# Rescheduling of the base sums, the second normalisation's copies and the last batch's routing across GpSimd, ScalarE, TensorE and VectorE

A Trainium2 kernel in raw Bass, reviewed for correctness before it was run.

## The reference

~~~python
import numpy as np
import jax
import jax.numpy as jnp
def _softmax(x, axis=-1):
    return jax.nn.softmax(x, axis=axis)
def _gelu(x):
    return jax.nn.gelu(x, approximate=True)
def _silu(x):
    return jax.nn.silu(x)
def _sigmoid(x):
    return jax.nn.sigmoid(x)
def _layernorm(x, axis=-1, eps=1e-05):
    m = jnp.mean(x, axis=axis, keepdims=True)
    v = jnp.var(x, axis=axis, keepdims=True)
    return (x - m) / jnp.sqrt(v + eps)
def _scatter_add(tgt, idx, src, axis=0):
    return tgt.at[idx].add(src)
def _segment_sum(src, seg, n):
    return jax.ops.segment_sum(src, seg, n)
kernel_name = 'mk_seq_preln_d1_jaxref_r8_0cb931'
def setup_inputs(seed: int=0):
    np.random.seed(seed)
    _w = jnp.asarray
    def _L0_attn_setup():
        import jax, jax.numpy as jnp
        import numpy as np
        DIM = 128
        STATE = 128
        BATCH, SEQ = (4, 512)
        key = jax.random.key(seed)
        ks = jax.random.split(key, 12)
        s = 1.0 / np.sqrt(DIM)
        s4 = 1.0 / np.sqrt(DIM // 4)
        ss = 1.0 / np.sqrt(STATE)
        inp = {'x': jax.random.normal(ks[0], (BATCH, SEQ, DIM), dtype=jnp.float32), 'W_B': jax.random.uniform(ks[1], (DIM, STATE), minval=-s, maxval=s), 'b_B': jax.random.uniform(ks[2], (STATE,), minval=-s, maxval=s), 'W_C': jax.random.uniform(ks[3], (DIM, STATE), minval=-s, maxval=s), 'b_C': jax.random.uniform(ks[4], (STATE,), minval=-s, maxval=s), 'W_dt1': jax.random.uniform(ks[5], (DIM, DIM // 4), minval=-s, maxval=s), 'b_dt1': jax.random.uniform(ks[6], (DIM // 4,), minval=-s, maxval=s), 'W_dt2': jax.random.uniform(ks[7], (DIM // 4, STATE), minval=-s4, maxval=s4), 'b_dt2': jnp.full((STATE,), -4.0, dtype=jnp.float32), 'omega_base': jax.random.normal(ks[8], (STATE,)) * 0.1, 'D': jnp.ones((DIM,), dtype=jnp.float32), 'W_out': jax.random.uniform(ks[9], (STATE, DIM), minval=-ss, maxval=ss), 'b_out': jax.random.uniform(ks[10], (DIM,), minval=-ss, maxval=ss)}
        return inp
    _L0_attn_in = _L0_attn_setup()
    def _L0_ffn_setup():
        import jax, jax.numpy as jnp
        import numpy as np
        NUM_EXPERTS = 8
        TOP_K = 2
        FIXED_IDX = 0
        D_MODEL = 128
        D_FF = 512
        B, S = (4, 256)
        def _route(flat_x, Wr):
            logits = flat_x @ Wr.T
            probs = jax.nn.softmax(logits.astype(jnp.float32), axis=-1).astype(flat_x.dtype)
            fixed_probs = probs[:, FIXED_IDX:FIXED_IDX + 1]
            remaining = probs[:, 1:]
            other_probs, other_local = jax.lax.top_k(remaining, TOP_K - 1)
            other_idx = other_local + 1
            topk_idx = jnp.concatenate([jnp.full((flat_x.shape[0], 1), FIXED_IDX, dtype=jnp.int32), other_idx], axis=1)
            topk_probs = jnp.concatenate([fixed_probs, other_probs], axis=1)
            topk_probs = topk_probs / jnp.clip(topk_probs.sum(axis=-1, keepdims=True), 1e-09)
            gates = jnp.sum(jax.nn.one_hot(topk_idx, NUM_EXPERTS, dtype=topk_probs.dtype) * topk_probs[..., None], axis=1)
            return gates
        key = jax.random.key(seed)
        ks = jax.random.split(key, 5)
        scale_r = 1.0 / np.sqrt(D_MODEL)
        return {'x': jax.random.normal(ks[0], (B, S, D_MODEL), dtype=jnp.float32), 'Wr': jax.random.normal(ks[1], (NUM_EXPERTS, D_MODEL), dtype=jnp.float32) * scale_r, 'W1': jax.random.normal(ks[2], (NUM_EXPERTS, D_FF, D_MODEL), dtype=jnp.float32) * scale_r, 'W2': jax.random.normal(ks[3], (NUM_EXPERTS, D_MODEL, D_FF), dtype=jnp.float32) * (1.0 / np.sqrt(D_FF)), 'W3': jax.random.normal(ks[4], (NUM_EXPERTS, D_FF, D_MODEL), dtype=jnp.float32) * scale_r}
    _L0_ffn_in = _L0_ffn_setup()
    _d = {'L0_attn_x': _L0_attn_in['x'], 'L0_attn_W_B': _L0_attn_in['W_B'], 'L0_attn_b_B': _L0_attn_in['b_B'], 'L0_attn_W_C': _L0_attn_in['W_C'], 'L0_attn_b_C': _L0_attn_in['b_C'], 'L0_attn_W_dt1': _L0_attn_in['W_dt1'], 'L0_attn_b_dt1': _L0_attn_in['b_dt1'], 'L0_attn_W_dt2': _L0_attn_in['W_dt2'], 'L0_attn_b_dt2': _L0_attn_in['b_dt2'], 'L0_attn_omega_base': _L0_attn_in['omega_base'], 'L0_attn_D': _L0_attn_in['D'], 'L0_attn_W_out': _L0_attn_in['W_out'], 'L0_attn_b_out': _L0_attn_in['b_out'], 'L0_ffn_Wr': _L0_ffn_in['Wr'], 'L0_ffn_W1': _L0_ffn_in['W1'], 'L0_ffn_W2': _L0_ffn_in['W2'], 'L0_ffn_W3': _L0_ffn_in['W3']}
    _x0 = _d['L0_attn_x']
    _d['L0_attn_x'] = jax.random.normal(jax.random.fold_in(jax.random.key(seed), 1), (4, 512, 128), dtype=_x0.dtype)
    del _x0
    return _d
def reference(L0_attn_x, L0_attn_W_B, L0_attn_b_B, L0_attn_W_C, L0_attn_b_C, L0_attn_W_dt1, L0_attn_b_dt1, L0_attn_W_dt2, L0_attn_b_dt2, L0_attn_omega_base, L0_attn_D, L0_attn_W_out, L0_attn_b_out, L0_ffn_Wr, L0_ffn_W1, L0_ffn_W2, L0_ffn_W3):
    def _L0_attn_ref(x, W_B, b_B, W_C, b_C, W_dt1, b_dt1, W_dt2, b_dt2, omega_base, D, W_out, b_out):
        import jax, jax.numpy as jnp
        import numpy as np
        DIM = 128
        STATE = 128
        BATCH, SEQ = (4, 512)
        Bm = x @ W_B + b_B
        Cm = x @ W_C + b_C
        dt = jax.nn.softplus((x @ W_dt1 + b_dt1) @ W_dt2 + b_dt2)
        omega = omega_base * dt
        phi = jnp.cumsum(omega, axis=1)
        content = Bm * x[..., :STATE]
        cphi, sphi = (jnp.cos(phi), jnp.sin(phi))
        memory_real = jnp.cumsum(content * cphi, axis=1)
        memory_imag = jnp.cumsum(content * sphi, axis=1)
        retrieved = Cm * (memory_real * cphi + memory_imag * sphi)
        y = retrieved @ W_out + b_out + D * x
        return y
    def _L0_ffn_ref(x, Wr, W1, W2, W3):
        import jax, jax.numpy as jnp
        import numpy as np
        NUM_EXPERTS = 8
        TOP_K = 2
        FIXED_IDX = 0
        D_MODEL = 128
        D_FF = 512
        B, S = (4, 256)
        def _route(flat_x, Wr):
            logits = flat_x @ Wr.T
            probs = jax.nn.softmax(logits.astype(jnp.float32), axis=-1).astype(flat_x.dtype)
            fixed_probs = probs[:, FIXED_IDX:FIXED_IDX + 1]
            remaining = probs[:, 1:]
            other_probs, other_local = jax.lax.top_k(remaining, TOP_K - 1)
            other_idx = other_local + 1
            topk_idx = jnp.concatenate([jnp.full((flat_x.shape[0], 1), FIXED_IDX, dtype=jnp.int32), other_idx], axis=1)
            topk_probs = jnp.concatenate([fixed_probs, other_probs], axis=1)
            topk_probs = topk_probs / jnp.clip(topk_probs.sum(axis=-1, keepdims=True), 1e-09)
            gates = jnp.sum(jax.nn.one_hot(topk_idx, NUM_EXPERTS, dtype=topk_probs.dtype) * topk_probs[..., None], axis=1)
            return gates
        batch, seq, d_model = x.shape
        flat_x = x.reshape(batch * seq, d_model)
        gates = _route(flat_x, Wr)
        out = jnp.zeros_like(flat_x)
        for e in range(NUM_EXPERTS):
            h = jax.nn.silu(flat_x @ W1[e].T) * (flat_x @ W3[e].T)
            out = out + gates[:, e:e + 1] * (h @ W2[e].T)
        return out.reshape(batch, seq, d_model)
    x = L0_attn_x
    x = x + _L0_attn_ref(_layernorm(x, axis=-1), L0_attn_W_B, L0_attn_b_B, L0_attn_W_C, L0_attn_b_C, L0_attn_W_dt1, L0_attn_b_dt1, L0_attn_W_dt2, L0_attn_b_dt2, L0_attn_omega_base, L0_attn_D, L0_attn_W_out, L0_attn_b_out)
    x = x + _L0_ffn_ref(_layernorm(x, axis=-1), L0_ffn_Wr, L0_ffn_W1, L0_ffn_W2, L0_ffn_W3)
    return x
_drawn_inputs = setup_inputs
def setup_inputs(seed=0):
    import zlib
    import numpy as np
    out = dict(_drawn_inputs(seed))
    spreads = {'L0_attn_b_dt2': (-4.0, 0.2), 'L0_attn_D': (1.0, 0.2)}
    factors = {'L0_attn_W_dt1': 6.366,
     'L0_attn_b_dt1': 6.72,
     'L0_attn_W_dt2': 4.269,
     'L0_attn_b_out': 4.36}
    for name, (base, spread) in spreads.items():
        noise = np.random.default_rng([zlib.crc32(name.encode()), seed]).standard_normal(out[name].shape)
        drawn = base * np.exp(spread * noise) if base else spread * noise
        out[name] = jnp.asarray(drawn.astype(out[name].dtype))
    for name, factor in factors.items():
        out[name] = (out[name] * factor).astype(out[name].dtype)
    return out
~~~

## The kernel before

This version passed the check below.

Parts that the change does not touch are left out, as marked.

~~~python
from contextlib import ExitStack
import math
import numpy as np
import concourse.bass as bass
from concourse import mybir
P = 128
F32 = mybir.dt.float32
F32R = mybir.dt.float32r
BF16 = mybir.dt.bfloat16
I32 = mybir.dt.int32
U32 = mybir.dt.uint32
ALU = mybir.AluOpType
ACT = mybir.ActivationFunctionType
AX = mybir.AxisListType
BATCH, SEQ, DIM, DT_RANK = 4, 512, 128, 32
TOKENS = BATCH * SEQ
NT = TOKENS // P
TB = SEQ // P
EXPERTS, FF = 8, 512
NE = EXPERTS - 1
KF = FF // P
TILES = (TOKENS + NE * (P - 1)) // P
REGION = NT
TAIL = TILES - TOKENS // P
SORTED = NE * REGION + TAIL
ROW = DIM + 2
TOKENS_OFF = 2 * TOKENS
EPS = 1e-5
SET_LN_EXP, SET_SILU_SIN = 6, 18
MAGIC = 1.5 * 2.0 ** 23
ZROWS = 2
TWO_PI = 6.283185
def build(nc, x, rows, w_dt, w_att, w_ff, out, scratch):
    with ExitStack() as ctx:
        def sb(name, shape, dt=F32):
            return ctx.enter_context(nc.sbuf_tensor(name, shape, dt))
        def sem(name):
            return ctx.enter_context(nc.semaphore(name))
        bank = [ctx.enter_context(nc.psum_tensor(f"bank{i}", [P, 512], F32)) for i in range(8)]
# ... lines 40 to 45 left out
        vec = wa[:, 3 * DIM + EXPERTS:]
        w_e0 = sb("w_e0", [P, 3 * FF])
        stage = sb("stage", [P, 2, 3 * FF])
        turn = sb("turn", [P, 1])
        RANKS_AT = TB * EXPERTS
        half_pi = sb("half_pi", [P, 1])
        row = sb("row", [P, 2, DIM])
        ident = sb("ident", [P, P])
        tri = sb("tri", [P, P], BF16)
        ones_bf = sb("ones_bf", [P, P], BF16)
        zrow = sb("zrow", [P, ZROWS * ROW])
        minus_half = sb("minus_half", [P, NT])
        xt = sb("xt", [P, NT, DIM])
        st = sb("st", [P, NT, 6])
        mv = sb("mv", [P, NT, 2])
        rstd, vpe = sb("rstd", [P, NT]), sb("vpe", [P, NT])
        xn = sb("xn", [P, NT, DIM])
        xnD = sb("xnD", [P, 2, TB, DIM])
        spare = sb("spare", [P, 1])
        xnT = sb("xnT", [P, TOKENS])
        one = sb("one", [P, SEQ])
        x2 = xt
        xn2 = sb("xn2", [P, TB, DIM])
        xn2T = xn[:].rearrange("p j d -> p (j d)")
        xn2S = sb("xn2S", [P, SEQ])
        pay = sb("pay", [P, NT, ROW])
        sil = sb("sil", [P, 2, FF])
        hT0 = sb("hT0", [P, KF, SEQ])
        y0T = sb("y0T", [P, SEQ])
        y0 = xnT[:].rearrange("p (j d) -> p j d", d=DIM)
        ex = sb("ex", [P, NT, EXPERTS + 1])
        eq, pos3 = sb("eq", [P, TB, NE]), sb("pos3", [P, TB, NE])
        oh = sb("oh", [P, NT, NE], BF16)
        seen = sb("seen", [P, NE], BF16)
        seen_b = sb("seen_b", [P, NE])
        mx8, mx7, mn = sb("mx8", [P, TB]), sb("mx7", [P, TB]), sb("mn", [P, TB])
        zs, pr, gs = sb("zs", [P, TB]), sb("pr", [P, TB, 2]), sb("gs", [P, TB])
# ... lines 83 to 94 left out
        SPLIT = 2 * 3 * FF
        HELD = 5
        with ExitStack() as early:
            def eb(name, shape, dt=F32):
                return early.enter_context(nc.sbuf_tensor(name, shape, dt))
# ... lines 100 to 139 left out
        s_out = sem("s_out")
        def batch(t, b):
            return t[:, bass.ds(b * SEQ, SEQ)]
        def tiles(t, b):
            return t[:, bass.ds(b * TB, TB), :]
        def hold(eng):
            eng.wait_ge(c_id, 1)
        scr_tiles = scratch.rearrange("(t p) c -> t p c", p=P)
# ... lines 148 to 150 left out
        def _(sp):
            for b in range(BATCH):
                sp.dma_start(xt[:, b * TB:(b + 1) * TB, :],
                             x[b * SEQ:(b + 1) * SEQ, :].rearrange("(j p) d -> p j d", p=P)).then_inc(s_xb[b], 16)
            sp.dma_start(row[:], rows.partition_broadcast(P)).then_inc(s_v, 16)
            sp.wait_ge(s_w, 16)
            sp.dma_start(w_e0[:], w_ff[:, 0:3 * FF]).then_inc(s_e0, 16)
# ... lines 158 to 162 left out
            sp.dma_start(scratch.rearrange("(p t c) d -> p t (c d)", p=P, c=ZROWS),
                         zrow[:].rearrange("p (o c) -> p o c", o=1).to_broadcast([P, SORTED // ZROWS, ZROWS * ROW])).then_inc(s_zero, 16)
            for e in range(3, EXPERTS):
                sp.wait_ge(w_lo, e - 2)
# ... lines 167 to 172 left out
            for t in range(2):
                load_tile(t, t)
            sp.wait_ge(base_out, BATCH)
            sp.dma_start(out.rearrange("(j p) d -> p j d", p=P), y0).then_inc(s_base, 16)
            with sp.Fori(1, TILES // 2) as i:
                for q in range(2):
                    t = 2 * i + q
# ... lines 180 to 184 left out
        def _(pool):
            pool.memset(ident[:], 0.0).then_inc(c_ones, 1)
            pool.memset(ones_bf[:], 1.0).then_inc(c_ones, 1)
            pool.memset(minus_half[:], -0.5).then_inc(c_ones, 1)
            pool.memset(one[:], 1.0).then_inc(c_ones, 1)
            pool.wait_ge(c_ones, 4)
            pool.affine_select(out=ident[:], in_=ident[:], compare_op=ALU.not_equal, fill=1.0, base=0,
                               pattern=[[-1, P]], channel_multiplier=1).then_inc(c_id, 1)
            pool.affine_select(out=tri[:], in_=ones_bf[:], compare_op=ALU.is_ge, fill=0.0, base=-1,
                               pattern=[[1, P]], channel_multiplier=-1).then_inc(c_pool, 1)
            pool.memset(half_pi[:], math.pi / 2).then_inc(c_pool, 1)
            pool.memset(zrow[:], 0.0).then_inc(zeros_set, 1)
            for b in range(BATCH):
                of = slice(b * TB, (b + 1) * TB)
                pool.wait_ge(ln1_var, b + 1)
                pool.tensor_tensor(rstd[:, of], vpe[:, of], minus_half[:, of], ALU.pow).then_inc(ln1_rstd, 1)
            pool.iota(eidx[:], pattern=[[0, TB], [1, NE]], base=0, channel_multiplier=0,
                      allow_small_or_imprecise_dtypes=True).then_inc(c_pool, 1)
            pool.iota(starts[:], pattern=[[REGION, NE]], base=0, channel_multiplier=0,
                      allow_small_or_imprecise_dtypes=True).then_inc(c_pool, 1)
            pool.iota(tno[:], pattern=[[1, TILES], [0, NE]], base=0, channel_multiplier=0,
                      allow_small_or_imprecise_dtypes=True).then_inc(c_pool, 1)
            pool.iota(pay[:, :, DIM + 1:DIM + 2], pattern=[[P, NT], [0, 1]], base=-TOKENS_OFF, channel_multiplier=1,
                      allow_small_or_imprecise_dtypes=True).then_inc(tok_set, 1)
            pool.wait_ge(c_pool, 5)
            pool.tensor_copy(seen[:], starts[:]).then_inc(seen_set, 1)
            pool.tensor_scalar(magic_starts[:], starts[:], MAGIC, None, ALU.add).then_inc(seen_set, 1)
            pool.wait_ge(s_v, 16)
            pool.wait_ge(xn_ready, BATCH)
            with pool.Fori(0, BATCH // 2) as i:
                for q in range(2):
                    b = 2 * i + q
                    pool.tensor_tensor(xnD[:, q, :, :], tiles(xn, b), row[:, 0:1, :].to_broadcast([P, TB, DIM]), ALU.mult).then_inc(pstep, 1)
                    flat = tiles(xt, b)
                    pool.tensor_tensor(flat, flat, row[:, 1:2, :].to_broadcast([P, TB, DIM]), ALU.add).then_inc(pstep, 1)
                    pool.wait_ge(pstep, 2 * b + 2)
                    pool.tensor_tensor(spare[:], minus_half[:, 0:1], minus_half[:, 0:1], ALU.mult)
                    pool.tensor_tensor(flat, flat, xnD[:, q, :, :], ALU.add).then_inc(base_done, 1)
            def low_parts(e):
                pool.wait_ge(w_hi, e)
                pool.tensor_tensor(wx[:, e - 1, 1, :], stage[:, (e - 1) % 2, :],
                                   wx[:, e - 1, 0, :].bitcast(F32), ALU.subtract).then_inc(w_lo, 1)
            def sort_rows(b):
                pool.wait_ge(pay_gate, b + 1)
                pool.wait_ge(pay_done, b + 1)
                pool.wait_ge(pos_ready, b + 1)
                for j in range(b * TB, (b + 1) * TB):
                    pool.indirect_dma_start(scratch, bass.IndirectOffsetOnAxis(pos_i[:, j:j + 1], 0),
                                            pay[:, j, :], None).then_inc(s_sort, 16)
            def turned_contents(b):
                pool.wait_ge(cont_done, b + 1)
                pool.wait_ge(sin_done, b + 1)
                if b:
                    pool.wait_ge(mi_done, b)
                    pool.wait_ge(ret_done, b)
                pool.tensor_tensor(csn[:], batch(cont, b), sn[:], ALU.mult).then_inc(csn_done, 1)
                pool.wait_ge(cos_done, b + 1)
                pool.tensor_tensor(cc[:], batch(cont, b), cs[:], ALU.mult).then_inc(cc_done, 1)
            def retrieved_sin(b):
                pool.wait_ge(mi_done, b + 1)
                pool.tensor_tensor(mis[:], mi[:], sn[:], ALU.mult).then_inc(mis_done, 1)
            turned_contents(0)
            retrieved_sin(0)
            low_parts(1)
            turned_contents(1)
            for b, experts in enumerate(((2, 3), (4,), (5,), (6, 7))):
                pool.wait_ge(ln2_var, b + 1)
                pool.tensor_tensor(rstd[:, 0:TB], vpe[:, 0:TB], minus_half[:, 0:TB], ALU.pow).then_inc(ln2_rstd, 1)
                if b == 1:
                    pool.wait_ge(tok_set, 1)
                    pool.wait_ge(s_zero, 16)
                if b == 0:
                    retrieved_sin(1)
                elif b + 1 < BATCH:
                    turned_contents(b + 1)
                    retrieved_sin(b + 1)
                if b:
                    sort_rows(b - 1)
                for e in experts:
                    low_parts(e)
            sort_rows(BATCH - 1)
            pool.wait_ge(s_base, 16)
            for t in range(TILES):
                pool.wait_ge(dtok, t + 1)
                pool.wait_ge(dy, t + 1)
                pool.indirect_dma_start(out, bass.IndirectOffsetOnAxis(ytok[:, t:t + 1], 0),
                                        ys[:, t * DIM:(t + 1) * DIM], None, bounds_check=TOKENS - 1,
                                        oob_is_err=False, compute_op=ALU.add).then_inc(s_out, 16)
            pool.wait_ge(s_out, 16 * TILES)
        @block.scalar
        def _(act):
            act.dma_start(wd[:], w_dt).then_inc(s_wd, 16)
            act.dma_start(wa[:], w_att).then_inc(s_w, 16)
            def load_table(which):
                act.add_instruction(mybir.InstLoadActFuncSet(
                    name=nc.get_next_instruction_name(), act_func_set_id=which, ins=[], outs=[]))
            load_table(SET_LN_EXP)
            act.wait_ge(wdt_mm, 1)
            act.activation(wdt[:], bank[6][:, 0:DIM], ACT.Copy).then_inc(wdt_sb, 1)
            def keep_turned(b):
                act.wait_ge(xn_T, b + 1)
                act.activation(batch(xnT, b), bank[4 * (b % 2)][:], ACT.Copy).then_inc(xnT_ready, 1)
            def softplus(b):
                act.wait_ge(dt_mm, b + 1)
                act.wait_ge(bdt_sb, 1)
                act.activation(r_abs[:], bank[DT_BANK[b]][:], ACT.Abs, bias=bdt[:, 0:1]).then_inc(abs_done, 1)
                act.wait_ge(abs_done, b + 1)
                act.activation(batch(r_log, b), r_abs[:], ACT.Exp, scale=-1.0).then_inc(exp_done, 1)
                act.wait_ge(exp_done, b + 1)
                act.activation(batch(r_log, b), batch(r_log, b), ACT.Ln, bias=1.0).then_inc(log_done, 1)
            keep_turned(0)
            keep_turned(1)
            softplus(0)
            keep_turned(2)
            softplus(1)
            keep_turned(3)
            softplus(2)
            softplus(3)
            load_table(SET_SILU_SIN)
            def phase(b, first=False):
                act.wait_ge(nf_done, b + 1)
                if not first:
                    act.wait_ge(ret_done, b)
                act.activation(naf[:], nf[:], ACT.Abs).then_inc(naf_done, 1)
                act.activation(sn[:], nf[:], ACT.Sin, scale=-TWO_PI).then_inc(sin_done, 1)
                act.wait_ge(naf_done, b + 1)
                act.activation(cs[:], naf[:], ACT.Sin, scale=-TWO_PI, bias=half_pi[:, 0:1]).then_inc(cos_done, 1)
            def high_parts(e):
                q = (e - 1) % 2
                act.wait_ge(s_st[q], 16 * ((e + 1) // 2))
                act.activation(wx[:, e - 1, 0, :], stage[:, q, :], ACT.Copy).then_inc(w_hi, 1)
            def keep_norm(b, first=False):
                hold(act)
                act.wait_ge(xn2_done, b + 1)
                act.activation(tiles(pay, b)[:, :, 0:DIM], xn2[:], ACT.Copy).then_inc(pay_done, 1)
                hold(act)
                act.wait_ge(xn2_T, b + 1)
                act.activation(batch(xn2T, b), bank[5][:], ACT.Copy).then_inc(xn2T_ready, 1)
                if not first:
                    act.wait_ge(lg_mm, b)
                act.activation(xn2S[:], bank[5][:], ACT.Copy).then_inc(xn2S_ready, 1)
            def silu0(b, k, first=False):
                act.wait_ge(h_mm, KF * b + k + 1)
                if not first or k >= 2:
                    act.wait_ge(h_done, KF * b + k - 1)
                act.activation(sil[:, k % 2, :], bank[2 * (k % 2)][:], ACT.Silu).then_inc(sil_done, 1)
            def keep_y0(b):
                act.wait_ge(down0_mm, KF * (b + 1))
                if b:
                    act.wait_ge(y0_T, b)
                act.activation(y0T[:], bank[DOWN0_BANK[b]][:], ACT.Copy).then_inc(y0T_ready, 1)
            def exponentials(b):
                load_table(SET_LN_EXP)
                act.wait_ge(z_ready, b + 1)
                act.activation(tiles(ex, b), tiles(ex, b), ACT.Exp).then_inc(rt_exp, 1)
                load_table(SET_SILU_SIN)
            act.wait_ge(c_pool, 2)
            phase(0, True)
            high_parts(1)
            high_parts(2)
            phase(1)
            high_parts(3)
            keep_norm(0, True)
            exponentials(0)
            high_parts(4)
            for b in range(1, BATCH):
                if b + 1 < BATCH:
                    phase(b + 1)
                silu0(b - 1, 0, b == 1)
                silu0(b - 1, 1, b == 1)
                keep_norm(b)
                silu0(b - 1, 2, b == 1)
                silu0(b - 1, 3, b == 1)
                exponentials(b)
                keep_y0(b - 1)
                if b + 4 < EXPERTS:
                    high_parts(b + 4)
            for k in range(KF):
                silu0(BATCH - 1, k)
            keep_y0(BATCH - 1)
            def turn_x(t, q, i, first=False):
                hold(act)
                act.wait_ge(xs_T, t + 1)
                act.wait_ge(s_xs[q], 16 * (i + 1))
                if not first:
                    act.wait_ge(dh_mm, t - 1)
                act.activation(xh[:, q, :], bank[5][:, 0:P], ACT.Copy).then_inc(xh_ready, 1)
                act.activation(gt[:, bass.ds(t, 1)], xs[:, q, DIM:DIM + 1], ACT.Copy).then_inc(dgate, 1)
            def high_h(t, q, first=False):
                act.wait_ge(dh_T, t + 1)
                if not first:
                    act.wait_ge(dy_mm, t - 1)
                act.activation(hh[:, q, :], bank[4 + 2 * q][:], ACT.Copy).then_inc(hh_ready, 1)
            def silu(t, q, first=False):
                act.wait_ge(dh1_mm, t + 1)
                if not first:
                    act.wait_ge(dh, t - 1)
                act.activation(sil[:, q, :], bank[2 * q][:], ACT.Silu).then_inc(dsil, 1)
            def keep_y(t, q):
                hold(act)
                act.wait_ge(dy_mm, t + 1)
                act.wait_ge(dgate, t + 1)
                act.activation(ys[:, bass.ds(t * DIM, DIM)], bank[7][:, 0:DIM], ACT.Copy,
                               scale=gt[:, bass.ds(t, 1)]).then_inc(dy, 1)
            turn_x(0, 0, 0, True)
# ... lines 390 to 413 left out
        def _(pe):
# ... lines 415 to 419 left out
            def turn(b):
                pe.wait_ge(xn_ready, b + 1)
                if b >= 2:
                    pe.wait_ge(xnT_ready, b - 1)
# ... lines 424 to 426 left out
            def project_dt(b):
                pe.wait_ge(xnT_ready, b + 1)
                mm(bank[DT_BANK[b]][:], wdt[:], batch(xnT, b), start=True, stop=True).then_inc(dt_mm, 1)
            def project_b(b):
                pe.wait_ge(s_w, 16)
                if b >= 2:
                    pe.wait_ge(abs_done, b - 1)
                    pe.wait_ge(pos_done, b - 1)
                mm(bank[B_BANK[b]][:], wB, batch(xnT, b), start=True, stop=True).then_inc(b_mm, 1)
            def project_c(b):
                mm(bank[5][:], wC, batch(xnT, b), start=True, stop=True).then_inc(c_mm, 1)
            turn(0)
            turn(1)
# ... lines 440 to 450 left out
            project_b(3)
            pe.wait_ge(abs_done, BATCH)
            pe.wait_ge(pos_done, BATCH)
            project_c(0)
            def out_proj(b, first=False):
                pe.wait_ge(ret_done, b + 1)
                if not first:
# ... lines 458 to 460 left out
                last.then_inc(y_mm, 1)
            def turn2(b, first=False):
                pe.wait_ge(xn2_done, b + 1)
                pe.wait_ge(ret_done, b + 1)
                for j in range(TB):
                    last = pe.transpose(bank[5][:, j * P:(j + 1) * P], xn2[:, j, :], ident[:])
                last.then_inc(xn2_T, 1)
            def logits(b, first=False):
                pe.wait_ge(xn2S_ready, b + 1)
                if not first:
                    pe.wait_ge(z_ready, b)
                    pe.wait_ge(rank_read, b)
                for j in range(TB):
                    last = mm(bank[6][:, j * EXPERTS:(j + 1) * EXPERTS], xn2S[:, j * P:(j + 1) * P], wR, start=True, stop=True)
                last.then_inc(lg_mm, 1)
            def hidden0(b, k):
                if b or k >= 2:
                    pe.wait_ge(h_done, KF * b + k - 1)
                pair = 2 * (k % 2)
                mm(bank[pair][:], w_e0[:, k * P:(k + 1) * P], batch(xn2T, b), start=True, stop=True)
                mm(bank[pair + 1][:], w_e0[:, FF + k * P:FF + (k + 1) * P], batch(xn2T, b), start=True, stop=True).then_inc(h_mm, 1)
            def down0(b, k):
                pe.wait_ge(h_done, KF * b + k + 1)
                if k == 0:
                    if b == BATCH - 1:
                        pe.wait_ge(x2_done, BATCH)
                    elif b:
                        pe.wait_ge(base_out, b)
                mm(bank[DOWN0_BANK[b]][:], w_e0[:, 2 * FF + k * DIM:2 * FF + (k + 1) * DIM], hT0[:, k, :],
                   start=(k == 0), stop=(k == KF - 1)).then_inc(down0_mm, 1)
            def turn_y0(b):
                pe.wait_ge(y0T_ready, b + 1)
                for j in range(TB):
                    last = pe.transpose(bank[DOWN0_BANK[b]][:, j * P:(j + 1) * P], y0T[:, j * P:(j + 1) * P], ident[:])
                last.then_inc(y0_T, 1)
            def ranks(b):
                pe.wait_ge(oh_done, b + 1)
                pe.wait_ge(z_ready, b + 1)
                if b:
                    pe.wait_ge(seen_done, b)
                else:
                    pe.wait_ge(seen_set, 1)
                at = RANKS_AT
                past = seen[:].rearrange("p (o e) -> p o e", o=1).to_broadcast([P, TB, NE])
                mm(bank[6][:, at:at + TB * NE], tri[:], tiles(oh, b), start=True, stop=False)
                mm(bank[6][:, at:at + TB * NE], ones_bf[:], past, start=False, stop=False)
                for j in range(TB - 1):
                    after = oh[:, b * TB + j:b * TB + j + 1, :].to_broadcast([P, TB - 1 - j, NE])
                    last = mm(bank[6][:, at + (j + 1) * NE:at + TB * NE], ones_bf[:], after, start=False, stop=(j == TB - 2))
                if b == BATCH - 1:
                    at += TB * NE
                    mm(bank[6][:, at:at + NE], ones_bf[:], seen[:], start=True, stop=False)
                    for j in range(TB):
                        last = mm(bank[6][:, at:at + NE], ones_bf[:], oh[:, b * TB + j, :], start=False, stop=(j == TB - 1))
                last.then_inc(rank_mm, 1)
            out_proj(0, True)
            turn2(0, True)
            logits(0, True)
            project_c(1)
            pe.wait_ge(s_e0, 16)
            pe.wait_ge(cont_done, BATCH)
            for b in range(1, BATCH):
                out_proj(b)
                if b >= 2:
                    turn_y0(b - 2)
                hidden0(b - 1, 0)
                ranks(b - 1)
                hidden0(b - 1, 1)
                turn2(b)
                down0(b - 1, 0)
                hidden0(b - 1, 2)
                logits(b)
                if b + 1 < BATCH:
                    project_c(b + 1)
                down0(b - 1, 1)
                hidden0(b - 1, 3)
                down0(b - 1, 2)
                down0(b - 1, 3)
            b = BATCH - 1
            hidden0(b, 0)
            ranks(b)
            turn_y0(b - 1)
            hidden0(b, 1)
            for k in range(KF):
                down0(b, k)
                if k + 2 < KF:
                    hidden0(b, k + 2)
            def turn_x(t, q, i, first=False):
                pe.wait_ge(s_xs[q], 16 * (i + 1))
                if not first:
                    pe.wait_ge(xl_ready, t)
                pe.transpose(bank[5][:, 0:P], xs[:, q, 0:DIM], ident[:]).then_inc(xs_T, 1)
            PARTS = ((0, 0), (1, 0), (0, 1))
            def weights(e, part, at, n):
                return wx[:, bass.ds(e, 1), part, at:at + n].rearrange("p o n -> p (o n)")
            def up(bk, m, e, t, q):
                for n, (low, part) in enumerate(PARTS):
                    last = mm(bank[bk][:], (xh, xl)[low][:, q, :], weights(e, part, m * FF, FF), start=(n == 0), stop=(n == 2))
                return last
            def expert(t):
                return pe.value_load(expert_of[0:1, bass.ds(t, 1)], min_val=0, max_val=NE - 1)
            def turn_h(t, q, first=False):
                pe.wait_ge(dh, t + 1)
                if not first:
                    pe.wait_ge(hl_ready, t - 1)
                for k in range(KF):
                    last = pe.transpose(bank[4 + 2 * q][:, k * P:(k + 1) * P], hN[:, q, k * P:(k + 1) * P], ident[:])
                last.then_inc(dh_T, 1)
            def down(t, q, first=False):
                e = expert(t)
                pe.wait_ge(hl_ready, t + 1)
                if first:
                    pe.wait_ge(base_out, BATCH)
                else:
                    pe.wait_ge(dy, t)
                n = 0
                for k in range(KF):
                    for low, part in PARTS:
                        last = mm(bank[7][:, 0:DIM], (hh, hl)[low][:, q, k * P:(k + 1) * P],
# ... lines 580 to 613 left out
        def _(dve):
# ... lines 615 to 631 left out
            def normalise(b):
                dve.wait_ge(ln1_rstd, b + 1)
                for j in range(b * TB, (b + 1) * TB):
                    last = dve.tensor_scalar(xn[:, j, :], xt[:, j, :], mv[:, j, 0:1], rstd[:, j:j + 1],
                                             ALU.subtract, ALU.mult)
                last.then_inc(xn_ready, 1)
            def positive(b):
                dve.wait_ge(abs_done, b + 1)
                dve.tensor_scalar(batch(r_pos, b), bank[DT_BANK[b]][:], bdt[:, 0:1], 0.0, ALU.add, ALU.max).then_inc(pos_done, 1)
            def contents(b):
                dve.wait_ge(b_mm, b + 1)
                dve.scalar_tensor_tensor(out=batch(cont, b), in0=bank[B_BANK[b]][:], scalar=vec[:, 0:1], in1=batch(xnT, b),
                                         op0=ALU.add, op1=ALU.mult).then_inc(cont_done, 1)
            statistics1(0)
            statistics1(1)
# ... lines 647 to 650 left out
            dve.wait_ge(s_w, 16)
            dve.tensor_tensor(bdt[:], bank[6][:, DIM:DIM + 1], vec[:, 2:3], ALU.add).then_inc(bdt_sb, 1)
            dve.tensor_scalar(turn[:], vec[:, 3:4], 1.0 / (2.0 * math.pi), None, ALU.mult).then_inc(c_dve, 1)
            statistics1(3)
            normalise(2)
# ... lines 656 to 667 left out
            def memory_sin(b):
                dve.wait_ge(csn_done, b + 1)
                if b:
                    dve.wait_ge(mis_done, b)
                dve.tensor_tensor_scan(mi[:], one[:], csn[:], 0.0, ALU.mult, ALU.add).then_inc(mi_done, 1)
            def memory_cos(b):
                dve.wait_ge(cc_done, b + 1)
                link(dve.tensor_tensor_scan(mr[:], one[:], cc[:], 0.0, ALU.mult, ALU.add))
            def retrieve(b):
# ... lines 677 to 682 left out
                dve.scalar_tensor_tensor(out=ret[:], in0=bank[5][:], scalar=vec[:, 1:2], in1=mr[:],
                                         op0=ALU.add, op1=ALU.mult).then_inc(ret_done, 1)
            def residual(b):
                dve.wait_ge(y_mm, b + 1)
                dve.wait_ge(base_done, b + 1)
                dve.tensor_tensor(tiles(x2, b), bank[4][:].rearrange("p (j d) -> p j d", j=TB), tiles(xt, b),
                                  ALU.add).then_inc(x2_done, 1)
                dve.wait_ge(x2_done, b + 1)
                for j in range(TB):
# ... lines 692 to 694 left out
            def normalise2(b):
                dve.wait_ge(ln2_rstd, b + 1)
                if b:
                    dve.wait_ge(xn2_T, b)
                    dve.wait_ge(pay_done, b)
                for j in range(TB):
# ... lines 701 to 705 left out
            def choose(b):
                dve.wait_ge(lg_mm, b + 1)
                lg = bank[6][:, 0:TB * EXPERTS].rearrange("p (j e) -> p j e", j=TB)
                chosen = lg[:, :, 1:EXPERTS]
# ... lines 710 to 713 left out
                link(dve.scalar_tensor_tensor(out=eq[:], in0=eq[:], scalar=-16.0, in1=eidx[:], op0=ALU.mult, op1=ALU.add))
                dve.tensor_tensor(tiles(ex, b)[:, :, 0:EXPERTS], lg, over(mx8, EXPERTS), ALU.subtract).then_inc(z_ready, 1)
                link(dve.tensor_reduce(mn[:], eq[:], AX.X, ALU.min))
                dve.tensor_tensor(tiles(oh, b), eq[:], over(mn, NE), ALU.is_equal).then_inc(oh_done, 1)
            def positions(b):
                dve.wait_ge(rank_mm, b + 1)
                rank = bank[6][:, RANKS_AT:RANKS_AT + TB * NE].rearrange("p (j e) -> p j e", j=TB)
                dve.tensor_tensor(pos3[:], rank, tiles(oh, b), ALU.mult).then_inc(rank_read, 1)
                dve.wait_ge(rank_read, b + 1)
                link(dve.tensor_reduce(pos[:], pos3[:], AX.X, ALU.add))
                dve.tensor_copy(pos_i[:, b * TB:(b + 1) * TB], pos[:]).then_inc(pos_ready, 1)
            def count_seen(b):
                link(dve.tensor_reduce(seen_b[:], tiles(oh, b).rearrange("p j e -> p e j"), AX.X, ALU.add))
                dve.tensor_tensor(seen[:], seen[:], seen_b[:], ALU.add).then_inc(seen_done, 1)
            def gates(b):
                dve.wait_ge(rt_exp, b + 1)
                exb = tiles(ex, b)
# ... lines 731 to 739 left out
                dve.tensor_tensor(tiles(pay, b)[:, :, DIM:DIM + 1].rearrange("p j o -> p (j o)"), two[1], gs[:],
                                  ALU.mult).then_inc(pay_gate, 1)
                link(dve.tensor_tensor(g0[:, b * TB:(b + 1) * TB], two[0], gs[:], ALU.mult))
            def hidden0(b, k):
                dve.wait_ge(sil_done, KF * b + k + 1)
                if b:
                    dve.wait_ge(down0_mm, KF * (b - 1) + k + 1)
                dve.tensor_tensor(hT0[:, k, :], sil[:, k % 2, :], bank[2 * (k % 2) + 1][:], ALU.mult).then_inc(h_done, 1)
            def add_expert0(b):
                dve.wait_ge(y0_T, b + 1)
                for j in range(TB):
# ... lines 751 to 777 left out
            for b in range(1, BATCH):
                more = b + 1 < BATCH
                if more:
                    phases(b + 1)
                residual(b)
                gates(b - 1)
                if b >= 2:
                    add_expert0(b - 2)
                hidden0(b - 1, 0)
                normalise2(b)
                positions(b - 1)
                count_seen(b - 1)
                if more:
                    memory_sin(b + 1)
                hidden0(b - 1, 1)
                if more:
                    memory_cos(b + 1)
                hidden0(b - 1, 2)
                if more:
                    retrieve(b + 1)
                choose(b)
                hidden0(b - 1, 3)
            b = BATCH - 1
            hidden0(b, 0)
            positions(b)
            at = RANKS_AT + TB * NE
            link(dve.tensor_scalar(ntile[:], bank[6][:, at:at + NE], 1.0 / P, (P - 1.0) / P - 0.5 + 0.5 / P, ALU.mult, ALU.add))
            link(dve.tensor_scalar(ntile[:], ntile[:], MAGIC, None, ALU.add))
            link(dve.tensor_tensor(ntile[:], ntile[:], magic_starts[:], ALU.subtract))
            gates(b)
            link(dve.tensor_tensor_scan(tends[:], one[:, 0:NE], ntile[:], 0.0, ALU.mult, ALU.add))
            ends, skips = (t[:].rearrange("p (o e) -> p o e", o=1).to_broadcast([P, TILES, NE]) for t in (tends, spare_tiles))
            dve.tensor_scalar(spare_tiles[:], ntile[:], -1.0, float(REGION), ALU.mult, ALU.add)
            link(dve.tensor_tensor(tcmp[:], tno[:], ends, ALU.is_ge))
            link(dve.tensor_reduce(texp[:], tcmp[:], AX.X, ALU.add))
            dve.tensor_scalar(expert_of[:], texp[:], NE - 1.0, None, ALU.min).then_inc(experts_ready, 1)
            link(dve.tensor_tensor(tcmp[:], tcmp[:], skips, ALU.mult))
            link(dve.tensor_reduce(tskip[:], tcmp[:], AX.X, ALU.add))
            dve.tensor_tensor(place_of[:], tskip[:], tno[:, :, 0:1].rearrange("p t o -> p (t o)"), ALU.add).then_inc(places_ready, 1)
            add_expert0(b - 1)
            for k in range(1, KF):
                hidden0(b, k)
            add_expert0(b)
            def token(t, q, i):
                dve.wait_ge(s_xs[q], 16 * (i + 1))
                dve.tensor_scalar(ytok[:, bass.ds(t, 1)], xs[:, q, DIM + 1:DIM + 2], float(TOKENS_OFF), None,
                                  ALU.add).then_inc(dtok, 1)
            def low_x(t, q, first=False):
                dve.wait_ge(xh_ready, t + 1)
                if not first:
                    dve.wait_ge(dh_mm, t - 1)
                dve.tensor_tensor(xl[:, q, :], bank[5][:, 0:P], xh[:, q, :].bitcast(F32), ALU.subtract).then_inc(xl_ready, 1)
            def low_h(t, q, first=False):
                dve.wait_ge(hh_ready, t + 1)
                if not first:
                    dve.wait_ge(dy_mm, t - 1)
                dve.tensor_tensor(hl[:, q, :], bank[4 + 2 * q][:], hh[:, q, :].bitcast(F32), ALU.subtract).then_inc(hl_ready, 1)
            def hidden(t, q, first=False):
                dve.wait_ge(dsil, t + 1)
                dve.wait_ge(dh_mm, t + 1)
                if not first:
                    dve.wait_ge(dh_T, t - 1)
                dve.tensor_tensor(hN[:, q, :], sil[:, q, :], bank[2 * q + 1][:], ALU.mult).then_inc(dh, 1)
            for t in range(2):
                token(t, t, 0)
# ... lines 843 to 851 left out
            hidden(2, 0)
            with dve.Fori(1, TILES // 2 - 1) as i:
                for q in (1, 0):
                    t = 2 * i + 2 - q
# ... lines 856 to 863 left out
_OUT = (BATCH, SEQ, DIM)
def kernel(**a):
# ... lines 866 to 884 left out
    for name, v in put.items():
        v = np.ascontiguousarray(v)
        arrays[name + "_in"] = v
        args.append(nc.dram_tensor(name + "_in", v.shape, mybir.dt.from_np(v.dtype), kind="ExternalInput").ap())
    out = nc.dram_tensor("out_0", [TOKENS, DIM], F32, kind="ExternalOutput").ap()
    scratch = nc.dram_tensor("sorted_rows", [SORTED * P, ROW], F32, kind="Internal").ap()
# ... lines 891 to 894 left out
~~~

## The change

The change shortens the path to the first batch's state recurrence and to the last batch's routing. The GpSimd base sums are unrolled into `base(b)`, each waiting only for its own batch, and spread between the turned contents. ScalarE now hands `xn2S` to the router first and makes the `xn2T` and `pay` copies afterwards. The last batch's exponentials, ranks, positions and gates move ahead of expert 0's remaining work, and `low_parts(7)` moves behind the last row sort.

~~~diff
--- before.py
+++ after.py
@@ -60,9 +60,8 @@
         mv = sb("mv", [P, NT, 2])
         rstd, vpe = sb("rstd", [P, NT]), sb("vpe", [P, NT])
         xn = sb("xn", [P, NT, DIM])
         xnD = sb("xnD", [P, 2, TB, DIM])
-        spare = sb("spare", [P, 1])
         xnT = sb("xnT", [P, TOKENS])
         one = sb("one", [P, SEQ])
         x2 = xt
         xn2 = sb("xn2", [P, TB, DIM])
@@ -209,18 +208,15 @@
             pool.wait_ge(c_pool, 5)
             pool.tensor_copy(seen[:], starts[:]).then_inc(seen_set, 1)
             pool.tensor_scalar(magic_starts[:], starts[:], MAGIC, None, ALU.add).then_inc(seen_set, 1)
             pool.wait_ge(s_v, 16)
-            pool.wait_ge(xn_ready, BATCH)
-            with pool.Fori(0, BATCH // 2) as i:
-                for q in range(2):
-                    b = 2 * i + q
-                    pool.tensor_tensor(xnD[:, q, :, :], tiles(xn, b), row[:, 0:1, :].to_broadcast([P, TB, DIM]), ALU.mult).then_inc(pstep, 1)
-                    flat = tiles(xt, b)
-                    pool.tensor_tensor(flat, flat, row[:, 1:2, :].to_broadcast([P, TB, DIM]), ALU.add).then_inc(pstep, 1)
-                    pool.wait_ge(pstep, 2 * b + 2)
-                    pool.tensor_tensor(spare[:], minus_half[:, 0:1], minus_half[:, 0:1], ALU.mult)
-                    pool.tensor_tensor(flat, flat, xnD[:, q, :, :], ALU.add).then_inc(base_done, 1)
+            def base(b):
+                pool.wait_ge(xn_ready, b + 1)
+                xb, wide = tiles(xt, b), [P, TB, DIM]
+                pool.tensor_tensor(xnD[:, b % 2, :, :], tiles(xn, b), row[:, 0:1, :].to_broadcast(wide), ALU.mult).then_inc(pstep, 1)
+                pool.tensor_tensor(xb, xb, row[:, 1:2, :].to_broadcast(wide), ALU.add).then_inc(pstep, 1)
+                pool.wait_ge(pstep, 2 * b + 2)
+                pool.tensor_tensor(xb, xb, xnD[:, b % 2, :, :], ALU.add).then_inc(base_done, 1)
             def low_parts(e):
                 pool.wait_ge(w_hi, e)
                 pool.tensor_tensor(wx[:, e - 1, 1, :], stage[:, (e - 1) % 2, :],
                                    wx[:, e - 1, 0, :].bitcast(F32), ALU.subtract).then_inc(w_lo, 1)
@@ -242,13 +238,16 @@
                 pool.tensor_tensor(cc[:], batch(cont, b), cs[:], ALU.mult).then_inc(cc_done, 1)
             def retrieved_sin(b):
                 pool.wait_ge(mi_done, b + 1)
                 pool.tensor_tensor(mis[:], mi[:], sn[:], ALU.mult).then_inc(mis_done, 1)
+            base(0)
+            base(1)
             turned_contents(0)
             retrieved_sin(0)
+            base(2)
             low_parts(1)
             turned_contents(1)
-            for b, experts in enumerate(((2, 3), (4,), (5,), (6, 7))):
+            for b, experts in enumerate(((2, 3), (4,), (5,), (6,))):
                 pool.wait_ge(ln2_var, b + 1)
                 pool.tensor_tensor(rstd[:, 0:TB], vpe[:, 0:TB], minus_half[:, 0:TB], ALU.pow).then_inc(ln2_rstd, 1)
                 if b == 1:
                     pool.wait_ge(tok_set, 1)
@@ -259,11 +258,14 @@
                     turned_contents(b + 1)
                     retrieved_sin(b + 1)
                 if b:
                     sort_rows(b - 1)
+                if b == 0:
+                    base(3)
                 for e in experts:
                     low_parts(e)
             sort_rows(BATCH - 1)
+            low_parts(7)
             pool.wait_ge(s_base, 16)
             for t in range(TILES):
                 pool.wait_ge(dtok, t + 1)
                 pool.wait_ge(dy, t + 1)
@@ -312,21 +314,19 @@
             def high_parts(e):
                 q = (e - 1) % 2
                 act.wait_ge(s_st[q], 16 * ((e + 1) // 2))
                 act.activation(wx[:, e - 1, 0, :], stage[:, q, :], ACT.Copy).then_inc(w_hi, 1)
-            def keep_norm(b, first=False):
-                hold(act)
+            def keep_norm(b):
+                act.wait_ge(xn2_T, b + 1)
+                if b:
+                    act.wait_ge(lg_mm, b)
+                act.activation(xn2S[:], bank[5][:], ACT.Copy).then_inc(xn2S_ready, 1)
+                act.activation(batch(xn2T, b), bank[5][:], ACT.Copy).then_inc(xn2T_ready, 1)
                 act.wait_ge(xn2_done, b + 1)
                 act.activation(tiles(pay, b)[:, :, 0:DIM], xn2[:], ACT.Copy).then_inc(pay_done, 1)
-                hold(act)
-                act.wait_ge(xn2_T, b + 1)
-                act.activation(batch(xn2T, b), bank[5][:], ACT.Copy).then_inc(xn2T_ready, 1)
-                if not first:
-                    act.wait_ge(lg_mm, b)
-                act.activation(xn2S[:], bank[5][:], ACT.Copy).then_inc(xn2S_ready, 1)
-            def silu0(b, k, first=False):
+            def silu0(b, k):
                 act.wait_ge(h_mm, KF * b + k + 1)
-                if not first or k >= 2:
+                if b or k >= 2:
                     act.wait_ge(h_done, KF * b + k - 1)
                 act.activation(sil[:, k % 2, :], bank[2 * (k % 2)][:], ACT.Silu).then_inc(sil_done, 1)
             def keep_y0(b):
                 act.wait_ge(down0_mm, KF * (b + 1))
@@ -343,20 +343,24 @@
             high_parts(1)
             high_parts(2)
             phase(1)
             high_parts(3)
-            keep_norm(0, True)
+            keep_norm(0)
             exponentials(0)
             high_parts(4)
             for b in range(1, BATCH):
                 if b + 1 < BATCH:
                     phase(b + 1)
-                silu0(b - 1, 0, b == 1)
-                silu0(b - 1, 1, b == 1)
+                silu0(b - 1, 0)
+                silu0(b - 1, 1)
                 keep_norm(b)
-                silu0(b - 1, 2, b == 1)
-                silu0(b - 1, 3, b == 1)
-                exponentials(b)
+                silu0(b - 1, 2)
+                if b + 1 < BATCH:
+                    silu0(b - 1, 3)
+                    exponentials(b)
+                else:
+                    exponentials(b)
+                    silu0(b - 1, 3)
                 keep_y0(b - 1)
                 if b + 4 < EXPERTS:
                     high_parts(b + 4)
             for k in range(KF):
@@ -533,13 +537,14 @@
                 if b + 1 < BATCH:
                     project_c(b + 1)
                 down0(b - 1, 1)
                 hidden0(b - 1, 3)
+                if b == BATCH - 1:
+                    ranks(b)
                 down0(b - 1, 2)
                 down0(b - 1, 3)
             b = BATCH - 1
             hidden0(b, 0)
-            ranks(b)
             turn_y0(b - 1)
             hidden0(b, 1)
             for k in range(KF):
                 down0(b, k)
@@ -795,17 +800,20 @@
                 hidden0(b - 1, 2)
                 if more:
                     retrieve(b + 1)
                 choose(b)
+                if b == BATCH - 1:
+                    positions(b)
+                    gates(b)
                 hidden0(b - 1, 3)
             b = BATCH - 1
             hidden0(b, 0)
-            positions(b)
             at = RANKS_AT + TB * NE
             link(dve.tensor_scalar(ntile[:], bank[6][:, at:at + NE], 1.0 / P, (P - 1.0) / P - 0.5 + 0.5 / P, ALU.mult, ALU.add))
             link(dve.tensor_scalar(ntile[:], ntile[:], MAGIC, None, ALU.add))
             link(dve.tensor_tensor(ntile[:], ntile[:], magic_starts[:], ALU.subtract))
-            gates(b)
+            add_expert0(b - 1)
+            hidden0(b, 1)
             link(dve.tensor_tensor_scan(tends[:], one[:, 0:NE], ntile[:], 0.0, ALU.mult, ALU.add))
             ends, skips = (t[:].rearrange("p (o e) -> p o e", o=1).to_broadcast([P, TILES, NE]) for t in (tends, spare_tiles))
             dve.tensor_scalar(spare_tiles[:], ntile[:], -1.0, float(REGION), ALU.mult, ALU.add)
             link(dve.tensor_tensor(tcmp[:], tno[:], ends, ALU.is_ge))
@@ -813,10 +821,9 @@
             dve.tensor_scalar(expert_of[:], texp[:], NE - 1.0, None, ALU.min).then_inc(experts_ready, 1)
             link(dve.tensor_tensor(tcmp[:], tcmp[:], skips, ALU.mult))
             link(dve.tensor_reduce(tskip[:], tcmp[:], AX.X, ALU.add))
             dve.tensor_tensor(place_of[:], tskip[:], tno[:, :, 0:1].rearrange("p t o -> p (t o)"), ALU.add).then_inc(places_ready, 1)
-            add_expert0(b - 1)
-            for k in range(1, KF):
+            for k in range(2, KF):
                 hidden0(b, k)
             add_expert0(b)
             def token(t, q, i):
                 dve.wait_ge(s_xs[q], 16 * (i + 1))
~~~

## The check

The check is the build for the chip, then a run in the instruction-level simulator with its race detector on. The run must end, and the outputs must be finite and agree with the reference within bounds. The ways it can end:

A. it passes
B. a data race: two accesses to the same memory (SBUF, PSUM or DRAM) that nothing orders, a PSUM bank conflict among them
C. a semaphore race: a wait that different increments can meet, or an increment or clear that is not ordered with a wait and can change what the wait sees
D. deadlock or hang: instructions wait on each other for ever, whether the build finds the cycle, the simulator stops, or the run times out
E. NaN or inf turns up in an output or on the way
F. wrong values: finite, but they differ from the reference by more than the check allows
G. a read of memory that was never written or still holds another tile's data, or an access out of bounds
H. the build refuses the kernel: no space, an operand or instruction that the hardware rules do not allow, or a check of the builder such as low-precision accumulation
I. the chip stops the program with an error

## The review, before the run

**PSUM bank 5 and `xn2T` (riskiest).** `turn2(b)` writes bank 5, and `keep_norm(b)` reads it twice on ScalarE. Before, the order was `xn2T`, then `xn2S`, so `xn2S_ready >= b+1` also meant that the `xn2T` copy had finished.

Now `act.activation(xn2S[:], bank[5][:], ACT.Copy).then_inc(xn2S_ready, 1)` comes first, and the `xn2T` copy reads bank 5 after it. TensorE still relies on the old meaning in two places.

1. `logits(0, True)` waits only `pe.wait_ge(xn2S_ready, b + 1)`. The next call is `project_c(1)`, whose body is one `mm(bank[5][:], wC, batch(xnT, b), ...)` with no wait.
   - No wait on `xn2T_ready` or `pay_done` stands between them. TensorE may overwrite bank 5 while ScalarE still reads it for `xn2T`.
   - The four logits matmuls have only 8 columns each. The copy takes about (172+512)/1.2 = 570 ns by the Trainium skill's VectorE page ("DVE Perf Modes"), so a real overlap is likely.
   - The skill's PSUM page calls a TensorE write against a ScalarE read of one bank and quadrant a collision.
   - The same hole recurs at `project_c(2)` and `project_c(3)`.

2. `hidden0(0, 0)` reads `batch(xn2T, 0)` with no wait on `xn2T_ready`; no visible TensorE code waits on it.
   - Before it come `s_e0`, `cont_done` and `out_proj(1)`'s `ret_done >= 2`.
   - `ret_done >= 2` needs `phase(1)` and, through `logits(0)`, the `xn2S` copy, both of which precede the `xn2T` copy on ScalarE, so it says nothing about that copy. This is an unordered read after write.
   - At b = 2, `turn_y0(0)` happens to close it through `y0T_ready`.

The next `turn2` is safe: `normalise2(b)` waits `pay_done >= b`, and that increment is now the last of the three copies.

**`base(b)` on GpSimd: safe.** `xn_ready >= b+1` follows `statistics1(b)` and `normalise(b)`, the readers of that `xt` slice. `pstep >= 2b+2` needs both earlier steps, and all its increments come from GpSimd in order.
- `xnD[:, b % 2]` is reused two batches later, behind the intervening batch's `pstep` wait.
- `xn2T` overlays `xn`. The write of batch b follows `base(b)` through `base_done`, `residual`, `ln2_var`, `normalise2` and `turn2`.
- The removed `spare` instruction carried no data.

**Deadlock over base sums: none.** `residual(2)` needs `base_done` 3, and `base(2)` comes before `low_parts(1)`. `residual(3)` needs 4, and `base(3)` comes in GpSimd's trip 0. Their own waits on other engines are only on the early `normalise`.

**Staging weights: safe.** Loading expert 7 needs `w_lo` 5, reached in trip 2. Moving `low_parts(7)` therefore blocks no load, and `sort_rows(3)` needs only `pay_gate`, `pay_done` and `pos_ready` at 4.

**Last batch: no cycle.**
- TensorE reaches `ranks(3)` after `hidden0(2, 3)`, which needs `h_done` 10. VectorE has issued 11 before `choose(3)`, so `oh_done` and `z_ready` reach 4.
- `positions(3)` then gets `rank_mm` 4. `gates(3)` gets `rt_exp` 4: `exponentials(3)` waits for `z_ready` 4, which `choose(3)` raises before it, and now precedes `silu0(2, 3)`.
- `hidden0(2, 3)` on VectorE then gets `sil_done` 12.
- `add_expert0(2)` needs `y0_T` 3, reached through `down0_mm` 12 and `keep_y0(2)`. `hidden0(3, 1)` on TensorE needs `h_done` 12, already reached.

**Bank 6: safe.** `logits(3)` waits `rank_read` 3 before `ranks(3)` reuses the rank columns. `ranks(3)` also waits `z_ready` 4, after the reads of the logits, and `seen_done` 3 for `seen`.

**Shapes, dtypes and numerics** are unchanged; the same operations run in another order. `silu0`'s new condition `b or k >= 2` equals the old one.

**Least trust:** the swapped copies in `keep_norm`, with `project_c(b + 1)` behind `logits(b)`.

A 3%, B 91%, C 1%, D 2%, E 0.5%, F 1.5%, G 0.5%, H 0.25%, I 0.25%

Forecast: B.

## The result

The version failed with a data race.

~~~text
PsumBankConflict: PSUM bank conflict (core 0): PE WRITE(bank5) and the earlier Activation READ(bank5) both use PSUM bank 5, partitions 0-31, and nothing orders them: the earlier instruction is Activation instruction #30 and engine PE is only synchronized with Activation instructions through #29. Two engines may not access one 2048-byte PSUM bank within the same 32-partition quadrant at the same time, reads included and whether or not their bytes overlap (here partitions 0-127 on Activation and 0-127 on PE): the bank is one single-ported RAM per partition and the hardware does not arbitrate. On trn2 the NEFF runs to completion and NRT reports TRAINIUM_NC_ERROR_TYPE_PSUM_COLLISION (NRT_EXEC_COMPLETED_WITH_ERR, code 1004), a colliding read can return corrupted data and a colliding Activation or DVE write is mostly dropped; measured for every pairing of a PE write, an Activation read or write and a DVE read or write in one block, clean across quadrants and across banks. Order the two with a semaphore wait, or put them on different banks. (neuron-cc's scheduler fences such pairs, in a pass concourse does not run; Tile serializes the accesses to each PSUM bank.)
Prior Instruction I-503 : ACT Activation out=[dt.float32@xn_set:[[2048, 128], [1, 512]]] in=[dt.float32@bank5_set:[[512, 128], [1, 512]], 0, 1, 0] func=ActivationFunctionType.Copy  update:S[xn2T_ready]++1
Current Instruction I-827 :  PE Matmult out=[dt.float32@bank5_set:[[512, 128], [1, 512]]] in=[dt.float32@xnT_set+512:[[2048, 128], [1, 512]], dt.float32@wa_set+128:[[396, 128], [1, 128]]] start_tensor_calc=True stop_tensor_calc=True tile_size=(128, 128) tile_position=(0, 0)  update:S[c_mm]++1
~~~

## The repair

A later version passed the same check. Against the failing version:

~~~diff
--- before.py
+++ after.py
@@ -432,18 +432,20 @@
                 pe.wait_ge(xnT_ready, b + 1)
                 mm(bank[DT_BANK[b]][:], wdt[:], batch(xnT, b), start=True, stop=True).then_inc(dt_mm, 1)
             def project_b(b):
                 pe.wait_ge(s_w, 16)
                 if b >= 2:
                     pe.wait_ge(abs_done, b - 1)
                     pe.wait_ge(pos_done, b - 1)
                 mm(bank[B_BANK[b]][:], wB, batch(xnT, b), start=True, stop=True).then_inc(b_mm, 1)
             def project_c(b):
+                if b:
+                    pe.wait_ge(xn2T_ready, b)
                 mm(bank[5][:], wC, batch(xnT, b), start=True, stop=True).then_inc(c_mm, 1)
             turn(0)
             turn(1)
             pe.wait_ge(wdt_sb, 1)
             pe.wait_ge(bdt_sb, 1)
             project_dt(0)
             turn(2)
             project_dt(1)
             project_b(0)
~~~

## Why

**The fault.** `turn2(b)` fills bank 5 with the transposed `xn2`, and `keep_norm(b)` on ScalarE reads that bank twice. The change put the two reads in this order:

`act.activation(xn2S[:], bank[5][:], ACT.Copy).then_inc(xn2S_ready, 1)`
`act.activation(batch(xn2T, b), bank[5][:], ACT.Copy).then_inc(xn2T_ready, 1)`

Before the change the `xn2T` copy came first. `logits(b)` waits `pe.wait_ge(xn2S_ready, b + 1)`, and in the old order that wait also covered the `xn2T` copy, because ScalarE had done it earlier. In the new order the wait covers only the first of the two reads.

On TensorE, `logits(0, True)` is followed by `project_c(1)`. Its whole body is the matmul `mm(bank[5][:], wC, batch(xnT, b), start=True, stop=True)`, with no wait. Nothing between the two waits for `xn2T_ready`.

**How the message comes about.** The operands identify both parties.
- The prior instruction reads bank 5, writes `xn_set` at offset 0 and raises `xn2T_ready`. `xn2T` is a view of `xn`, so this is the `xn2T` copy of batch 0.
- The current one is a matmul into bank 5 from `xnT_set+512` and `wa_set+128`, raising `c_mm`. With `SEQ = 512`, offset 512 is batch 1, so this is `project_c(1)`.
- The tool says TensorE is synchronized with Activation only through #29 and that the reader is #30. This fits the code: the `xn2S` copy stands directly before the `xn2T` copy, with no ScalarE instruction between them.

**The repair.** `project_c(b)` gains `if b:` and `pe.wait_ge(xn2T_ready, b)`. `project_c(1)` now waits for the first `xn2T` copy, and `project_c(2)` and `project_c(3)` wait for the second and third. `project_c(0)` needs no wait, since it precedes every `turn2`.

This is a cure. TensorE waits for the completion of the very read it would otherwise overwrite. It makes no cycle: the `xn2T` copy follows the `xn2S` copy with no wait between them, and TensorE has already waited for the latter in `logits`. The new copy order, which serves the router first, stays.

The same wait closes the second hole, the read of `batch(xn2T, 0)` in `hidden0(0, 0)`. TensorE executes `project_c(1)` before it, so `xn2T_ready >= 1` already holds. There is no `project_c(4)` for batch 3. There `down0(2, 2)` waits `h_done` 11, which needs `sil_done` 11 from `silu0(2, 2)`, which ScalarE runs after `keep_norm(3)`. That chain precedes `hidden0(3, 0)`.

**Lines unconnected with the fault.** The repair touches neither the unrolled `base(b)`, the dropped `spare` instruction, the moved `low_parts(7)`, nor the earlier `ranks`, `positions` and `gates`. The repaired version passed with them in place.

**Not settled.** The run shows only the first conflict. That `project_c(2)`, `project_c(3)` and the read in `hidden0(0, 0)` were unordered too is read from the visible code; whether the tool would have reported them was not run. Some lines of `out_proj` and of the VectorE order are left out. What the added wait costs in time is not shown.

## On a chip

Yes, it could do harm: the Trainium skill's PSUM page reports that a TensorE write meeting a ScalarE read in one bank and quadrant is not arbitrated, ends the run with status 1004 and can give the reader wrong data, which here would be `xn2T`. The tool message says the same. Whether the two would overlap in time on a given run is not shown, since nothing here ran on a chip.

## The review in hindsight

The review was right, in the letter and in the place. The deciding step was to ask what `xn2S_ready` had meant before the two copies changed places: "so `xn2S_ready >= b+1` also meant that the `xn2T` copy had finished". It then looked for the next TensorE write to bank 5 and found `project_c(1)` with "no wait". The tool named exactly that pair.

It left one small gap. It listed the unordered read in `hidden0(0, 0)` and said that `turn_y0(0)` closes it at b = 2, but did not close the case of batch 3. There `turn_y0(2)` comes after `hidden0(3, 0)`, so that argument does not carry over. The order comes instead from `down0(2, 2)`, and `hidden0(3, 0)` itself, waiting `h_done` 11, behind `silu0(2, 2)` and so behind `keep_norm(3)`. This did not affect the forecast.

## What to carry to other kernels

When two instructions of one engine change places, list every wait on the semaphore of the one that used to be last. Such a wait may have silently covered the other instruction, and after the swap it no longer does. For a PSUM bank, follow the bank to its next writer and check that this writer is ordered after every reader of the old contents, on each engine, not only after the reader that an earlier wait happens to name. A semaphore that is raised but that no visible code waits on, as `xn2T_ready` was on TensorE, is a hint that any order its instruction has with its users comes from elsewhere or is missing.
